# Macaron network: convolution, multi-head and strided attention, softmax-gated experts

A Trainium2 kernel in raw Bass, and a series of changes to it. Each change is traced through the code, then its result is given.

Sixteen units, two for each of eight sequences of 512 rows by 128 features, pass through normalisation, convolution, attention over 16 heads and eight softmax-gated experts, with a strided attention stage between the two halves. Every engine's program calls `run` over iterations -1 to 17; inside an iteration `walk` steps through 64 ticks and at each tick serves up to four overlapping units, in the order `2, 1, 0, -1`. Only semaphores order the engines, and `Unit.count(per_unit, k)` turns a unit number into a threshold. The PSUM bank `misc` is shared by many steps: before writing it the tensor engine calls `wait_misc`, which finds the preceding entry of `misc_uses` and waits for its release. The experts start at T 112 and pass 32 blocks per unit through `hid_ps`, a two-slot `hid`, and `hidh` and `hidl` rings of `RING = 4` slots.

## The inputs

The reference program's inputs, by name, type and shape:

~~~text
L0_attn_x: float32 [8, 512, 128]
L0_attn_Wq: float32 [128, 128]
L0_attn_bq: float32 [128]
L0_attn_Wk: float32 [128, 128]
L0_attn_bk: float32 [128]
L0_attn_Wv: float32 [128, 128]
L0_attn_bv: float32 [128]
L0_attn_Wo: float32 [128, 128]
L0_attn_bo: float32 [128]
L0_ffn_conv_w: float32 [128, 128, 3]
L0_ffn_conv_b: float32 [128]
L0_ffn_wqkv: float32 [384, 128]
L0_ffn_bqkv: float32 [384]
L0_ffn_wo: float32 [128, 128]
L0_ffn_bo: float32 [128]
L0_ffn_ln1_g: float32 [128]
L0_ffn_ln1_b: float32 [128]
L0_ffn_gate_w: float32 [128, 8]
L0_ffn_gate_b: float32 [8]
L0_ffn_w1: float32 [8, 128, 512]
L0_ffn_b1: float32 [8, 512]
L0_ffn_w2: float32 [8, 512, 128]
L0_ffn_b2: float32 [8, 128]
L0_ffn_ln2_g: float32 [128]
L0_ffn_ln2_b: float32 [128]
~~~

## The kernel

This version passes the check below. Parts that the changes do not touch are left out, as marked.

~~~python
from contextlib import ExitStack
import numpy as np
import concourse.bass as bass
from concourse import mybir
ALU = mybir.AluOpType
ACT = mybir.ActivationFunctionType
AX = mybir.AxisListType
F32 = mybir.dt.float32
F32R = mybir.dt.float32r
BF16 = mybir.dt.bfloat16
B, S, D = 8, 512, 128
H, DH = 16, 8
E, FF = 8, 512
TC = S // 128
FC = FF // 128
G, HG = 4, 4
SEG, DIL = 64, 4
EPS = 1e-5
SCALE = float(DH) ** -0.5
UNITS = 2 * B
PART_OF_ROW = ((0, 0, 0, 1, 1, 2), (0, 1, 2, 0, 1, 0))
PAIRS = len(PART_OF_ROW[0])
SCORE_ROWS = 96
MAX_ROW = 96
ALL_ROWS = 128
TICKS = 64
P2_AT = 24
PV_LAG = 5
EXPERTS_AT = 112
DOWN_LAG = 5
RING = 4
GATE_RING = 4
MID_FIRST = 6
class Unit:
    def __init__(self, number, parity):
        self.n, self.parity = number, parity
    def count(self, per_unit, k):
        return per_unit * self.n + k
def wait(eng, sem, value):
    if isinstance(value, int) and value <= 0:
        return
    eng.wait_ge(sem, value)
def macaron(nc, x, Wq, bq, Wk, bk, Wv, bv, Wo, bo, conv_w, conv_b, wqkv, bqkv, wo, bo2, ln1_g, ln1_b,
            gate_w, gate_b, w1, b1, w2, b2, ln2_g, ln2_b, out):
    with ExitStack() as ctx:
        def sb(name, shape, dt=F32):
            return ctx.enter_context(nc.sbuf_tensor(name, shape, dt))
        def psum(name):
            return ctx.enter_context(nc.psum_tensor(name, [128, 512], F32))
        def sem(name):
            return ctx.enter_context(nc.semaphore(name))
        score1 = [psum("score1a"), psum("score1b")]
        score2 = [psum("score2a"), psum("score2b")]
        ctx_ps = psum("ctx_ps")
        hid_ps = psum("hid_ps")
        y_ps = psum("y_ps")
        misc = psum("misc")
# ... lines 58 to 65 left out
        NV = E * FC + 8 + E
# ... lines 67 to 83 left out
        V = [sb(f"V{p}", [128, TC, H, DH + 1]) for p in range(2)]
# ... lines 85 to 95 left out
        gateT = sb("gateT", [E, S])
        hid = sb("hid", [128, 2, S])
        hidh, hidl = sb("hidh", [128, RING, S], F32R), sb("hidl", [128, RING, S], F32R)
        gate_b128 = sb("gate_b128", [128, GATE_RING, S])
        gated = sb("gated", [128, S])
# ... lines 101 to 105 left out
        NSG = S // SEG
# ... lines 107 to 112 left out
        mws = stage[:, 6 * D:9 * D].rearrange("p (j i) -> p j i", j=3)
        wo_raw = stage[:, 9 * D:10 * D]
        vec_rows = stage[0:NV, 10 * D:11 * D]
        dram = [nc.dram_tensor(f"{n}_dram", [3, H, DH, S], BF16).ap() for n in ("q_parts", "k_parts")]
        stream = nc.dram_tensor("stream_dram", [B, S, D], F32).ap()
        gate_dram = nc.dram_tensor("gate_dram", [E, S], F32).ap()
        s = {}
        for n in """
            ld_x ld_vec ld_small ld_conv ld_qkv ld_wo ld_mid ld_bc
            zero_v pack_zero ident0 ident_ready held_dve held_sp heads0 heads1 heads_ready mask_ready g2_half
            set_vT set_cols set_cT set_ch set_cl set_qT set_qh set_ql set_wv set_oT set_wo set_mh set_ml
            set_wh set_wl
            f_bn f_mv f_ve f_rs c_bn c_mv c_ve c_rs e_bn e_mv e_ve e_rs m_bn m_mv m_ve m_rs
            f_xn f_xT f_xh f_xl f_conv f_c f_ch f_cl f_qk f_p1 f_r1 f_p2 f_p3 f_v f_vs parts_out pack_in
            a_s1 a_max a_nmT a_m1 a_r1 a_m2 a_m3 a_m_in a_s2 a_exp a_pv a_ctx a_ctxT a_rden a_norm
            c_cT c_cTs c_x1 c_x1p c_xn c_xnT c_x1h c_x1f c_x1l gate_out gate_in
            c_gate f_in e_in e_stored m_in m_in2 m_stored c_lg c_gmax c_lg2 c_eg c_gsum c_ginv c_pr c_prT c_prTs
            h_mm h_hi h_full h_lo y_mm y_gated y_acc
            e_T e_t e_zn e_zg e_zb e_x
            m_xn m_xT m_xh m_xl m_q m_mq m_k m_qk m_s m_max m_sc m_ex m_sum m_inv m_wt m_w m_v m_o m_out m_t
            m_x
        """.split():
            assert n not in s, n
            s[n] = sem(n)
        def col(k):
            return cols[:, k:k + 1]
        def chunk(ap, c):
            return ap[:, c * 128:(c + 1) * 128]
        def rows_of(dram, b):
            at = dram[b:b + 1] if isinstance(b, int) else dram[bass.ds(b, 1)]
            return at.rearrange("a (c p) d -> p (a c) d", p=128)
        def chunks(tile):
            return tile[:].rearrange("p (c d) -> p c d", c=TC)
        s["ld_w"] = [sem(f"ld_w{k}") for k in range(GATE_RING)]
        LAST_UNIT = UNITS - 1
        misc_uses = sorted(
            [(17 + 16 * g - TICKS * b, b, "a_m3r", 4, g + 1) for g, b in ((0, 0), (1, 0), (2, 0), (3, 1))]
            + [(44 + 16 * g - TICKS * b, b, "a_norm", 4, g + 1) for g, b in ((0, 0), (1, 0), (2, 1), (3, 1))]
            + [(31, 1, "c_cTs", 1, 1), (34, 1, "c_x1p", 1, 1), (46, 1, "c_x1f", 1, 1), (48, 1, "c_lg", 1, 1),
               (53, 1, "c_prTs", 1, 1), (55, 2, "e_t", 1, 1)]
            + [(26, -1, "f_xl", 1, 1), (36, -1, "f_cl", 1, 1), (38, -1, "f_r1", 2, 1), (41, -1, "f_r1", 2, 2),
               (58, -1, "f_vs", 1, 1)]
            + [(8, "mid", "m_xl", 1, 1), (10, "mid", "m_mq", 1, 1), (14, "mid", "m_qk", 1, 1),
               (18, "mid", "m_sc", 1, 1), (22, "mid", "m_o", 1, 1), (24, "mid", "m_t", 1, 1)],
            key=lambda use: use[0])
        assert len({use[0] for use in misc_uses}) == len(misc_uses)
        def in_iteration(i0, back):
            if back == "mid":
                return MID_FIRST <= i0 < MID_FIRST + B
            return 0 <= i0 - back <= LAST_UNIT
        def wait_misc(pe, tick, i, i0):
            before = [(t, b, n, per, k, 0) for t, b, n, per, k in misc_uses if t < tick]
            earlier = [(t, b, n, per, k, 1) for t, b, n, per, k in misc_uses]
            for t, b, n, per, k, ago in reversed(earlier + before):
                if in_iteration(i0 - ago, b):
                    u = i - ago - (MID_FIRST if b == "mid" else b)
                    name = "a_r1" if n == "a_m3r" else n
                    wait(pe, s[name], per * u + k)
                    return
            wait(pe, s["set_mh"], 1)
            wait(pe, s["set_wo"], 1)
        def run(eng, iteration):
            for i in (-1, 0, 1):
                iteration(i, i % 2, i)
            for a, b in ((2, MID_FIRST), (MID_FIRST, MID_FIRST + B)):
                with eng.Fori(a, b, 2) as r:
                    iteration(r, 0, a + 2)
                    iteration(r + 1, 1, a + 3)
            for i in (14, 15, 16, 17):
                iteration(i, i % 2, i)
        def walk(i, parity, i0, unit_tick, mid_tick=None):
            for t in range(TICKS):
                if mid_tick and in_iteration(i0, "mid"):
                    mid_tick(t, Unit(i - MID_FIRST, parity), i, i0)
                for back in (2, 1, 0, -1):
                    if in_iteration(i0, back):
                        unit_tick(t + TICKS * back, Unit(i - back, (parity - back) % 2), t, i, i0)
        def staged(k):
            return gate_b128[:, k % GATE_RING, :], s["ld_w"][k % GATE_RING], 16 * (k // GATE_RING + 1)
        def split_of(k):
            if k < E:
                return [w[:, k * FF:(k + 1) * FF] for w in (w1h, w1l)]
            return [w[:, (k - E) * FC:(k - E + 1) * FC, :].rearrange("p f d -> p (f d)") for w in (w2h, w2l)]
        SPLIT_EVERY = TICKS // (2 * E)
        NM_AT = {17 + 16 * g: g for g in range(G)}
        CTX_AT = {44 + 16 * g: g for g in range(G)}
        LOADS_AT = {-16: 0, -6: 1, 9: 2, 25: 3}
        block = ctx.enter_context(nc.Block())
        @block.sync
        def _(sp):
            def load(dst, src, name):
                sp.dma_start(dst, src).then_inc(s[name], 16)
            def row(v):
                return v.rearrange("(a n) -> a n", a=1)
            for r in range(0, E):
                load(vec_rows[r * FC:(r + 1) * FC, :], b1[r].rearrange("(f p) -> f p", p=128), "ld_vec")
            load(vec_rows[V_CONV:V_CONV + 1, :], row(conv_b), "ld_vec")
            load(vec_rows[V_BQ:V_BQ + 2, :], bqkv[0:2 * D].rearrange("(a n) -> a n", a=2), "ld_vec")
            for k, v in ((V_G1, ln1_g), (V_B1, ln1_b), (V_MBQ, bq), (V_MBK, bk), (V_MBV, bv))[0:5]:
                load(vec_rows[k:k + 1, :], row(v), "ld_vec")
            load(vec_rows[V_B2:V_B2 + E, :], b2, "ld_vec")
            load(conv_raw, conv_w, "ld_conv")
# ... lines 215 to 225 left out
            def wait_sp(sem, value):
                wait(sp, sem, value)
                sp.sem_inc(s["held_sp"], 1)
            def tick(T, u, t, i, i0):
# ... lines 230 to 257 left out
                for half, at in ((0, 119), (1, 150)):
                    if T == at:
                        es = slice(half * GATE_RING, (half + 1) * GATE_RING)
                        wait_sp(s["gate_out"], u.count(16, 16))
                        wait_sp(s["y_gated"], u.count(8, half * GATE_RING))
                        if i0 < 2:
                            sp.wait_ge(s["set_wl"], 2 * E)
# ... lines 265 to 284 left out
            def ended_mids(i, i0):
                return i - MID_FIRST + 1 if i0 < MID_FIRST + B else B
            def mid(t, b, i, i0):
                if t == 0:
                    wait_sp(s["e_stored"], (b.n + 1) * 16)
                    wait_sp(s["m_out"], b.count(1, 0))
                    sp.dma_start(chunks(m_xn), rows_of(out, b.n % B)).then_inc(s["m_in"], 16)
                if t == 20:
                    wait_sp(s["e_stored"], (i - 2) * 16)
                    sp.dma_start(chunks(resid), rows_of(out, b.n % B)).then_inc(s["m_in2"], 16)
                if t == 27:
                    wait_sp(s["m_x"], b.count(1, 1))
                    sp.dma_start(rows_of(stream, b.n % B), chunks(resid)).then_inc(s["m_stored"], 16)
# ... lines 298 to 301 left out
        def _(pool):
# ... lines 303 to 319 left out
            def load_expert(k):
                src = w1[k] if k < E else w2[k - E].rearrange("(f p) d -> p f d", p=128)
                dst, loaded, _ = staged(k)
                if k >= E:
                    dst = dst.rearrange("p (f d) -> p f d", f=FC)
                if k >= GATE_RING:
                    pool.wait_ge(s["set_wl"], k + 1 - GATE_RING)
                pool.dma_start(dst, src).then_inc(loaded, 16)
            for k in range(GATE_RING):
                load_expert(k)
            def inv_std(key, n):
                _, mv, ve, rs = ln[key]
                wait(pool, s[f"{key}_mv"], n + 1)
                pool.tensor_tensor(ve[:], mv[:, :, 1], eps_t[:], ALU.add).then_inc(s[f"{key}_ve"], 1)
                wait(pool, s[f"{key}_ve"], n + 1)
                pool.tensor_tensor(ve[:], ve[:], minus_half[:], ALU.pow).then_inc(s[f"{key}_rs"], 1)
            def per_chunk(v):
                return v[:].unsqueeze(1).to_broadcast([128, TC, D])
            def tick(T, u, t, i, i0):
                if i0 == 0 and T == t and t % SPLIT_EVERY == 1 and t // SPLIT_EVERY + GATE_RING < 2 * E:
                    load_expert(t // SPLIT_EVERY + GATE_RING)
                if T == 22 - TICKS:
                    inv_std("f", u.n)
                if T == 100:
                    inv_std("c", u.n)
                m = T - EXPERTS_AT - 1
                if 0 <= m < 64 and m % 2 == 0:
                    n = m // 2
                    wait(pool, s["h_hi"], u.count(32, n + 1))
                    wait(pool, s["y_mm"], u.count(32, n + 1 - RING))
                    pool.tensor_tensor(hidl[:, n % RING, :], hid[:, n % 2, :], hidh[:, n % RING, :].bitcast(F32),
                                       ALU.subtract).then_inc(s["h_lo"], 1)
                m = T - EXPERTS_AT - 12
                if 0 <= m < 64 and m % 8 == 0:
                    e = m // 8
                    wait(pool, s["y_gated"], u.count(8, e + 1))
                    wait(pool, s["y_acc"], u.count(8, e))
                    ya = yacc[u.parity]
                    pool.tensor_tensor(ya[:], ya[:], gated[:], ALU.add).then_inc(s["y_acc"], 1)
                if T == 185:
                    inv_std("e", u.n)
                if T == 187:
                    wait(pool, s["e_zn"], u.count(1, 1))
                    wait(pool, s["g2_half"], 2)
                    pool.tensor_tensor(zn[:].rearrange("p (c d) -> p c d", c=TC),
                                       zn[:].rearrange("p (c d) -> p c d", c=TC), per_chunk(g2_b), ALU.mult)\
                        .then_inc(s["e_zg"], 1)
                    wait(pool, s["e_zg"], u.count(1, 1))
                    pool.tensor_tensor(zn[:].rearrange("p (c d) -> p c d", c=TC),
                                       zn[:].rearrange("p (c d) -> p c d", c=TC), per_chunk(b2_b), ALU.add)\
                        .then_inc(s["e_zb"], 1)
            def mid(t, b, i, i0):
                if t == 4:
                    inv_std("m", b.n)
            run(pool, lambda i, p, i0: walk(i, p, i0, tick, mid))
        @block.scalar
        def _(act):
# ... lines 377 to 383 left out
            def tick(T, u, t, i, i0):
                if i0 == 0 and T == t and t % SPLIT_EVERY == 0:
                    k = t // SPLIT_EVERY
                    src, loaded, value = staged(k)
# ... lines 388 to 396 left out
                if T == 36 - TICKS:
                    wait(act, s["f_conv"], u.count(1, 1))
                    wait(act, s["f_qk"], u.count(2, 0))
                    act.activation(ch[:], misc[:], ACT.Identity, bias=col(V_CONV)).then_inc(s["f_ch"], 1)
                    wait(act, s["c_x1"], u.n - 1)
                    act.activation(conv[u.parity][:], misc[:], ACT.Identity, bias=col(V_CONV))\
                        .then_inc(s["f_c"], 1)
                for k, at, bias in ((0, 38 - TICKS, V_BQ), (1, 41 - TICKS, V_BK)):
                    if T == at:
                        wait(act, s["f_qk"], u.count(2, k + 1))
                        wait(act, s["parts_out"], u.count(32, 0))
                        act.activation(parts[k][:, 0, :], misc[:], ACT.Identity, bias=col(bias))\
                            .then_inc(s["f_p1"], 1)
                    if T == at + 1:
# ... lines 411 to 435 left out
                    act.activation(ctxT[:], misc[:], ACT.Copy).then_inc(s["c_cTs"], 1)
                if T == 110:
                    wait(act, s["c_xnT"], u.count(1, 1))
                    wait(act, s["h_mm"], u.count(32, 0))
                    act.activation(x1h[:], misc[:], ACT.Identity, bias=col(V_B1), scale=col(V_G1))\
                        .then_inc(s["c_x1h"], 1)
                if T == 113:
                    wait(act, s["c_lg2"], u.count(1, 1))
                    act.activation(eg[:], lg2[:], ACT.Exp).then_inc(s["c_eg"], 1)
                if T == 117:
                    wait(act, s["c_prT"], u.count(1, 1))
                    wait(act, s["gate_out"], u.count(16, 0))
                    act.activation(gateT[:], misc[0:E, :], ACT.Copy).then_inc(s["c_prTs"], 1)
                m = T - EXPERTS_AT
                if 0 <= m < 64 and m % 2 == 0:
                    n = m // 2
                    wait(act, s["h_mm"], u.count(32, n + 1))
                    wait(act, s["h_lo"], u.count(32, n - 1))
                    act.activation(hid[:, n % 2, :], hid_ps[:], ACT.Relu, bias=col(n)).then_inc(s["h_full"], 1)
                if T == 183:
                    wait(act, s["e_T"], u.count(1, 1))
                    if i0 < UNITS + 1:
                        wait(act, s["c_xnT"], u.n + 2)
                    act.activation(zn[:], misc[:], ACT.Copy).then_inc(s["e_t"], 1)
            def mid(t, b, i, i0):
                if t == 8:
                    wait(act, s["m_xT"], b.count(1, 1))
                    wait(act, s["f_conv"], i + 1)
                    act.activation(mxh, misc[:], ACT.Copy).then_inc(s["m_xh"], 1)
                if t == 10:
                    wait(act, s["m_q"], b.count(1, 1))
                    act.activation(mq[:], misc[:], ACT.Identity, bias=col(V_MBQ)).then_inc(s["m_mq"], 1)
                if t == 19:
                    wait(act, s["m_sc"], b.count(1, 1))
                    act.activation(m_xn[:], m_xn[:], ACT.Exp, scale=SCALE).then_inc(s["m_ex"], 1)
            def iteration(i, p, i0):
                if i0 == 0:
                    act.wait_ge(s["set_oT"], 1)
                    act.wait_ge(s["set_ml"], 1)
                walk(i, p, i0, tick, mid)
            run(act, iteration)
        @block.vector
        def _(dve):
# ... lines 479 to 490 left out
            dve.tensor_tensor(cwl[:].rearrange("p j o -> p (j o)"), misc[:, 0:3 * D],
                              cwh[:].bitcast(F32).rearrange("p j o -> p (j o)"), ALU.subtract)\
                .then_inc(s["set_cl"], 1)
            dve.wait_ge(s["set_qh"], 1)
            dve.tensor_tensor(qkl[:].rearrange("p j o -> p (j o)"), misc[:, 0:2 * D],
                              qkh[:].bitcast(F32).rearrange("p j o -> p (j o)"), ALU.subtract)
            dve.tensor_copy(wvT[:], misc[:, 2 * D:3 * D]).then_inc(s["set_ql"], 1)
            dve.wait_ge(s["set_oT"], 1)
            dve.tensor_copy(woT[:], misc[:, 0:D]).then_inc(s["set_wo"], 1)
            dve.wait_ge(s["set_mh"], 1)
            dve.tensor_tensor(mwl[:], mws, mwh[:].bitcast(F32), ALU.subtract).then_inc(s["set_ml"], 1)
            dve.wait_ge(s["heads_ready"], 1)
            dve.tensor_reduce(dil_mask[:], heads8[:].rearrange("p (a r d) -> p r a d", r=DIL, d=DH), AX.XY,
                              ALU.max).then_inc(s["mask_ready"], 1)
            dve.wait_ge(s["ld_bc"], 16 * 6)
            def moments(key, n, src):
                st, mv, _, _ = ln[key]
                for c in range(TC):
                    last = dve.bn_stats(st[:, c, :], src(c))
                last.then_inc(s[f"{key}_bn"], 1)
                wait(dve, s[f"{key}_bn"], n + 1)
                dve.sem_inc(s["held_dve"], 1)
                for c in range(TC):
                    last = dve.bn_aggr(mv[:, c, :], st[:, c, :])
                last.then_inc(s[f"{key}_mv"], 1)
            def normalise(key, n, dst, src, done):
                _, mv, rs, _ = ln[key]
                wait(dve, s[f"{key}_rs"], n + 1)
                for c in range(TC):
                    last = dve.tensor_scalar(chunk(dst, c), src(c), mv[:, c, 0:1], rs[:, c:c + 1],
                                             ALU.subtract, ALU.mult)
                last.then_inc(s[done], 1)
            def tick(T, u, t, i, i0):
                if i0 == 0 and T == t and t % SPLIT_EVERY == 0:
                    k = t // SPLIT_EVERY
                    high, low = split_of(k)
                    dve.wait_ge(s["set_wh"], k + 1)
                    dve.tensor_tensor(low, staged(k)[0], high.bitcast(F32), ALU.subtract).then_inc(s["set_wl"], 1)
                m = T - EXPERTS_AT - 1
                if 0 <= m < 64 and m % 2 == 0:
                    n = m // 2
                    wait(dve, s["h_full"], u.count(32, n + 1))
                    wait(dve, s["y_mm"], u.count(32, n + 1 - RING))
                    dve.tensor_copy(hidh[:, n % RING, :], hid[:, n % 2, :]).then_inc(s["h_hi"], 1)
                m = T - EXPERTS_AT - 11
                if 0 <= m < 64 and m % 8 == 0:
                    e = m // 8
                    wait(dve, s["y_mm"], u.count(32, 4 * e + 4))
                    wait(dve, s["gate_in"], u.count(32, 16 * (e // GATE_RING + 1)))
                    wait(dve, s["y_acc"], u.count(8, e - 1))
                    dve.scalar_tensor_tensor(out=gated[:], in0=y_ps[:], scalar=col(V_B2 + e),
                                             in1=gate_b128[:, e % GATE_RING, :], op0=ALU.add, op1=ALU.mult)\
                        .then_inc(s["y_gated"], 1)
                if T == 184:
                    wait(dve, s["e_t"], u.count(1, 1))
                    moments("e", u.n, lambda c: chunk(zn, c))
                if T == 186:
                    normalise("e", u.n, zn, lambda c: chunk(zn, c), "e_zn")
                if T == 190:
                    wait(dve, s["e_zb"], u.count(1, 1))
                    wait(dve, s["e_in"], u.count(16, 16))
# ... lines 552 to 560 left out
                if T in NM_AT:
                    g = NM_AT[T]
                    wait(dve, s["a_m1"], u.count(4, g + 1))
                    dve.tensor_tensor(m_rest[:], misc[0:HG * TC, 0:128], m_parts[:, 0, :], ALU.subtract)\
                        .then_inc(s["a_r1"], 1)
                if T - 1 in NM_AT:
                    g = NM_AT[T - 1]
                    wait(dve, s["a_m2"], u.count(4, g + 1))
                    dve.tensor_tensor(m_parts[:, 2, :], m_rest[:], m_parts[:, 1, :], ALU.subtract)\
                        .then_inc(s["a_m3"], 1)
                if T in CTX_AT:
# ... lines 572 to 584 left out
                                      misc[:].rearrange("p (c d) -> p c d", c=TC),
                                      bo_b[:].unsqueeze(1).to_broadcast([128, TC, D]), ALU.add)\
                        .then_inc(s["c_x1p"], 1)
                if T == 99:
                    wait(dve, s["c_x1p"], u.count(1, 1))
                    moments("c", u.n, lambda c: chunk(x1n, c))
                if T == 101:
                    normalise("c", u.n, x1n, lambda c: chunk(x1n, c), "c_xn")
                if T == 110:
                    wait(dve, s["c_x1h"], u.count(1, 1))
                    wait(dve, s["e_T"], u.n - 1)
                    dve.tensor_scalar(yacc[u.parity][:], misc[:], col(V_G1), col(V_B1), ALU.mult, ALU.add)\
                        .then_inc(s["c_x1f"], 1)
                if T == 111:
                    wait(dve, s["c_x1f"], u.count(1, 1))
                    dve.tensor_tensor(x1l[:], yacc[u.parity][:], x1h[:].bitcast(F32), ALU.subtract)\
                        .then_inc(s["c_x1l"], 1)
                if T == 112:
                    wait(dve, s["c_gate"], u.count(1, 1))
                    dve.tensor_tensor(lg[:], misc[:, 0:TC * E].rearrange("p (c e) -> p c e", c=TC),
                                      gb_b[:].unsqueeze(1).to_broadcast([128, TC, E]), ALU.add)\
                        .then_inc(s["c_lg"], 1)
                    wait(dve, s["c_lg"], u.count(1, 1))
                    dve.tensor_reduce(gmax[:], lg[:], AX.X, ALU.max).then_inc(s["c_gmax"], 1)
                    wait(dve, s["c_gmax"], u.count(1, 1))
                    dve.tensor_tensor(lg2[:], lg[:], gmax[:].unsqueeze(2).to_broadcast([128, TC, E]),
                                      ALU.subtract).then_inc(s["c_lg2"], 1)
                if T == 114:
                    wait(dve, s["c_eg"], u.count(1, 1))
                    dve.tensor_reduce(gsum[:], eg[:], AX.X, ALU.add).then_inc(s["c_gsum"], 1)
                    wait(dve, s["c_gsum"], u.count(1, 1))
                    dve.reciprocal(ginv[:], gsum[:]).then_inc(s["c_ginv"], 1)
                    wait(dve, s["c_ginv"], u.count(1, 1))
                    dve.tensor_tensor(gate[u.parity][:], eg[:], ginv[:].unsqueeze(2).to_broadcast([128, TC, E]),
                                      ALU.mult).then_inc(s["c_pr"], 1)
                if T == 21 - TICKS:
                    wait(dve, s["f_in"], u.count(16, 16))
                    moments("f", u.n, lambda c: chunk(f_xn, c))
                if T == 23 - TICKS:
                    normalise("f", u.n, f_xn, lambda c: chunk(f_xn, c), "f_xn")
                if T == 26 - TICKS:
                    wait(dve, s["f_xh"], u.count(1, 1))
                    dve.tensor_tensor(xl[:, 1:S + 1], misc[:], xh[:, 1:S + 1].bitcast(F32), ALU.subtract)\
                        .then_inc(s["f_xl"], 1)
                if T == 36 - TICKS:
                    wait(dve, s["f_c"], u.count(1, 1))
                    dve.scalar_tensor_tensor(out=cl[:], in0=misc[:], scalar=col(V_CONV),
                                             in1=ch[:].bitcast(F32), op0=ALU.add, op1=ALU.subtract)\
                        .then_inc(s["f_cl"], 1)
                for k, at, bias in ((0, 38 - TICKS, V_BQ), (1, 41 - TICKS, V_BK)):
                    if T == at:
                        wait(dve, s["f_p1"], u.count(2, k + 1))
                        wait(dve, s["f_p3"], u.count(2, k))
                        dve.scalar_tensor_tensor(out=rest[:], in0=misc[:], scalar=col(bias),
                                                 in1=parts[k][:, 0, :], op0=ALU.add, op1=ALU.subtract)\
                            .then_inc(s["f_r1"], 1)
                    if T == at + 1:
                        wait(dve, s["f_p2"], u.count(2, k + 1))
                        dve.tensor_tensor(parts[k][:, 2, :], rest[:], parts[k][:, 1, :], ALU.subtract)\
                            .then_inc(s["f_p3"], 1)
                if T == 58 - TICKS:
                    wait(dve, s["f_v"], u.count(1, 1))
                    wait(dve, s["a_pv"], (u.n - 1) * 16)
# ... lines 648 to 651 left out
            def by_offset(ap):
                return ap.rearrange("p (n s r) -> p n r s", n=NSG, r=DIL)
            def over_steps(v):
                return v[:].unsqueeze(3).to_broadcast([128, NSG, DIL, SEG // DIL])
            def mid(t, b, i, i0):
# ... lines 657 to 661 left out
                if t == 8:
                    wait(dve, s["m_xh"], b.count(1, 1))
                    dve.tensor_tensor(mxl, misc[:], mxh.bitcast(F32), ALU.subtract).then_inc(s["m_xl"], 1)
                if t == 14:
                    wait(dve, s["m_k"], b.count(1, 1))
                    wait(dve, s["m_mq"], b.count(1, 1))
                    dve.scalar_tensor_tensor(out=mq[:], in0=misc[:], scalar=col(V_MBK), in1=mq[:],
                                             op0=ALU.add, op1=ALU.mult).then_inc(s["m_qk"], 1)
                if t == 18:
                    wait(dve, s["m_s"], b.count(1, 1))
                    dve.tensor_reduce(mmax[:], by_offset(misc[:]), AX.X, ALU.max).then_inc(s["m_max"], 1)
                    wait(dve, s["m_max"], b.count(1, 1))
                    dve.tensor_tensor(by_offset(m_xn[:]), by_offset(misc[:]), over_steps(mmax), ALU.subtract)\
                        .then_inc(s["m_sc"], 1)
                if t == 20:
# ... lines 677 to 688 left out
                if t == 22:
                    wait(dve, s["m_v"], b.count(1, 1))
                    wait(dve, s["m_w"], b.count(1, 1))
                    dve.scalar_tensor_tensor(out=m_xn[:], in0=misc[:], scalar=col(V_MBV), in1=m_xn[:],
                                             op0=ALU.add, op1=ALU.mult).then_inc(s["m_o"], 1)
                if t == 24:
# ... lines 695 to 705 left out
        def _(pe):
            def three(dst, hi, lo, rhi, rlo, start=True, stop=True):
                pe.matmul(dst, hi, rhi, start=start, stop=False)
                pe.matmul(dst, hi, rlo, start=False, stop=False)
                return pe.matmul(dst, lo, rhi, start=False, stop=stop)
# ... lines 711 to 728 left out
            def tick(T, u, t, i, i0):
# ... lines 730 to 748 left out
                if T == 58 - TICKS:
                    wait_misc(pe, t, i, i0)
                    wait(pe, s["f_c"], u.count(1, 1))
                    for c in range(TC):
                        last = pe.matmul(chunk(misc, c), chunk(conv[p], c), wvT[:], start=True, stop=True)
# ... lines 754 to 768 left out
                    wait(pe, s["a_norm"], u.count(4, 4))
                    for c in range(TC):
                        last = pe.transpose(chunk(misc, c), ctxs[:, c, :, :].rearrange("p h d -> p (h d)"), ident[:])
                    last.then_inc(s["c_cT"], 1)
                if T == 98:
                    wait_misc(pe, t, i, i0)
                    wait(pe, s["c_cTs"], u.count(1, 1))
                    for c in range(TC):
                        pe.matmul(chunk(misc, c), chunk(ctxT, c), woT[:], start=True, stop=False)
                        last = pe.matmul(chunk(misc, c), chunk(conv[p], c), ident[:], start=False, stop=True)
                    last.then_inc(s["c_x1"], 1)
                if T == 110:
                    wait_misc(pe, t, i, i0)
                    wait(pe, s["c_xn"], u.count(1, 1))
                    for c in range(TC):
                        last = pe.transpose(chunk(misc, c), chunk(x1n, c), ident[:])
                    last.then_inc(s["c_xnT"], 1)
                if T == 112:
                    wait_misc(pe, t, i, i0)
                    for c in range(TC):
                        last = pe.matmul(misc[:, c * E:(c + 1) * E], chunk(yacc[p], c), gws[:], start=True, stop=True)
                    last.then_inc(s["c_gate"], 1)
                if T == 117:
                    wait_misc(pe, t, i, i0)
                    wait(pe, s["c_pr"], u.count(1, 1))
                    for c in range(TC):
                        last = pe.transpose(misc[0:E, c * 128:(c + 1) * 128], gate[p][:, c, :], ident[:])
                    last.then_inc(s["c_prT"], 1)
                if T == 183:
                    wait_misc(pe, t, i, i0)
                    wait(pe, s["y_acc"], u.count(8, 8))
                    for c in range(TC):
                        last = pe.transpose(chunk(misc, c), chunk(yacc[p], c), ident[:])
                    last.then_inc(s["e_T"], 1)
                if P2_AT <= T < P2_AT + 64:
# ... lines 804 to 818 left out
                k = T - P2_AT - PV_LAG
                if 0 <= k < 64 and k % HG == 0:
                    n = k // HG
                    g, kc = divmod(n, TC)
# ... lines 823 to 829 left out
                        last = pe.matmul(ctx_ps[32 * j:32 * j + DH + 1, :], V[p][:, kc, g * HG + j, :],
                                         probs[:, n % 2, j, :], start=(kc == 0), stop=(kc == TC - 1))
                    last.then_inc(s["a_pv"], 1)
                m = T - EXPERTS_AT
                if 0 <= m < 64 and m % 2 == 0:
                    n = m // 2
                    if n == 0:
                        wait(pe, s["c_x1l"], u.count(1, 1))
                    if i0 < 2:
                        wait(pe, s["set_wl"], E)
                    wait(pe, s["h_full"], u.count(32, n))
                    w = slice(n * 128, (n + 1) * 128)
                    three(hid_ps[:], w1h[:, w], w1l[:, w], x1h[:], x1l[:]).then_inc(s["h_mm"], 1)
                m = T - EXPERTS_AT - DOWN_LAG
                if 0 <= m < 64 and m % 2 == 0:
                    n = m // 2
                    e, f = divmod(n, FC)
                    wait(pe, s["h_lo"], u.count(32, n + 1))
                    if f == 0:
                        wait(pe, s["y_gated"], u.count(8, e))
                        if i0 < 2:
                            wait(pe, s["set_wl"], 2 * E)
                    three(y_ps[:], w2h[:, n, :], w2l[:, n, :], hidh[:, n % RING, :], hidl[:, n % RING, :],
                          start=(f == 0), stop=(f == FC - 1)).then_inc(s["y_mm"], 1)
            def mid(t, b, i, i0):
                if t == 8:
                    wait_misc(pe, t, i, i0)
                    wait(pe, s["m_xn"], b.count(1, 1))
                    for c in range(TC):
                        last = pe.transpose(chunk(misc, c), chunk(m_xn, c), ident[:])
                    last.then_inc(s["m_xT"], 1)
                for k, at, done in ((0, 10, "m_q"), (1, 14, "m_k"), (2, 22, "m_v")):
                    if t == at:
                        wait_misc(pe, t, i, i0)
                        wait(pe, s["m_xl"], b.count(1, 1))
# ... lines 865 to 876 left out
_INS = ["L0_attn_x", "L0_attn_Wq", "L0_attn_bq", "L0_attn_Wk", "L0_attn_bk", "L0_attn_Wv", "L0_attn_bv",
# ... lines 878 to 880 left out
def kernel(**inputs):
    import concourse.bacc as bacc
    from concourse.bass_utils import run_bass_kernel_spmd
    nc = bacc.Bacc("TRN2", target_bir_lowering=False, num_devices=1)
    arrays, args = {}, []
    for name in _INS:
        a = np.ascontiguousarray(inputs[name])
        arrays[f"in_{name}"] = a
        args.append(nc.dram_tensor(f"in_{name}", a.shape, mybir.dt.from_np(a.dtype), kind="ExternalInput").ap())
    args.append(nc.dram_tensor("out", (B, S, D), F32, kind="ExternalOutput").ap())
    macaron(nc, *args)
    return run_bass_kernel_spmd(nc, [arrays], core_ids=[0]).results[0]["out"]
~~~

## The check

Each version is built for the chip and then run in the instruction-level simulator with its race detector on. The run must end, and the outputs must be finite and agree with the reference within bounds. A version can fail by a data race (a PSUM bank conflict among them), a semaphore race, a deadlock, NaN or inf, wrong values, a read of memory that it has not written, or a refusal by the build. The simulator fills memory that was never written with NaN and refuses most reads of bytes that still belong to an earlier tile.

## Change 1, to the kernel above

This one passes the check and is taken as given; a later change starts from it.

~~~diff
--- before.py
+++ after.py
@@ -194,6 +194,11 @@
                 return [w[:, k * FF:(k + 1) * FF] for w in (w1h, w1l)]
             return [w[:, (k - E) * FC:(k - E + 1) * FC, :].rearrange("p f d -> p (f d)") for w in (w2h, w2l)]
         SPLIT_EVERY = TICKS // (2 * E)
+        def hidden_rest(eng, u, n):
+            wait(eng, s["h_full"], u.count(32, n + 1))
+            wait(eng, s["y_mm"], u.count(32, n + 1 - RING))
+            eng.tensor_tensor(hidl[:, n % RING, :], hid[:, n % 2, :], hidh[:, n % RING, :].bitcast(F32),
+                              ALU.subtract).then_inc(s[f"h_lo{n % 2}"], 1)
         NM_AT = {17 + 16 * g: g for g in range(G)}
         CTX_AT = {44 + 16 * g: g for g in range(G)}
         LOADS_AT = {-16: 0, -6: 1, 9: 2, 25: 3}
~~~

## Change 2, on top of change 1

~~~diff
--- before.py
+++ after.py
@@ -127,7 +127,7 @@
             a_s1 a_max a_nmT a_m1 a_r1 a_m2 a_m3 a_m_in a_s2 a_exp a_pv a_ctx a_ctxT a_rden a_norm
             c_cT c_cTs c_x1 c_x1p c_xn c_xnT c_x1h c_x1f c_x1l gate_out gate_in
             c_gate f_in e_in e_stored m_in m_in2 m_stored c_lg c_gmax c_lg2 c_eg c_gsum c_ginv c_pr c_prT c_prTs
-            h_mm h_hi h_full h_lo y_mm y_gated y_acc
+            h_mm h_hi h_full h_lo0 h_lo1 y_mm y_gated y_acc
             e_T e_t e_zn e_zg e_zb e_x
             m_xn m_xT m_xh m_xl m_q m_mq m_k m_qk m_s m_max m_sc m_ex m_sum m_inv m_wt m_w m_v m_o m_out m_t
             m_x
@@ -348,12 +348,8 @@
                 if T == 100:
                     inv_std("c", u.n)
                 m = T - EXPERTS_AT - 1
-                if 0 <= m < 64 and m % 2 == 0:
-                    n = m // 2
-                    wait(pool, s["h_hi"], u.count(32, n + 1))
-                    wait(pool, s["y_mm"], u.count(32, n + 1 - RING))
-                    pool.tensor_tensor(hidl[:, n % RING, :], hid[:, n % 2, :], hidh[:, n % RING, :].bitcast(F32),
-                                       ALU.subtract).then_inc(s["h_lo"], 1)
+                if 0 <= m < 64 and m % 4 == 2:
+                    hidden_rest(pool, u, m // 2)
                 m = T - EXPERTS_AT - 12
                 if 0 <= m < 64 and m % 8 == 0:
                     e = m // 8
@@ -455,7 +451,9 @@
                 if 0 <= m < 64 and m % 2 == 0:
                     n = m // 2
                     wait(act, s["h_mm"], u.count(32, n + 1))
-                    wait(act, s["h_lo"], u.count(32, n - 1))
+                    wait(act, s["y_mm"], u.count(32, n + 1 - RING))
+                    act.activation(hidh[:, n % RING, :], hid_ps[:], ACT.Relu, bias=col(n)).then_inc(s["h_hi"], 1)
+                    wait(act, s[f"h_lo{n % 2}"], u.count(16, n // 2))
                     act.activation(hid[:, n % 2, :], hid_ps[:], ACT.Relu, bias=col(n)).then_inc(s["h_full"], 1)
                 if T == 183:
                     wait(act, s["e_T"], u.count(1, 1))
@@ -532,11 +530,8 @@
                     dve.wait_ge(s["set_wh"], k + 1)
                     dve.tensor_tensor(low, staged(k)[0], high.bitcast(F32), ALU.subtract).then_inc(s["set_wl"], 1)
                 m = T - EXPERTS_AT - 1
-                if 0 <= m < 64 and m % 2 == 0:
-                    n = m // 2
-                    wait(dve, s["h_full"], u.count(32, n + 1))
-                    wait(dve, s["y_mm"], u.count(32, n + 1 - RING))
-                    dve.tensor_copy(hidh[:, n % RING, :], hid[:, n % 2, :]).then_inc(s["h_hi"], 1)
+                if 0 <= m < 64 and m % 4 == 0:
+                    hidden_rest(dve, u, m // 2)
                 m = T - EXPERTS_AT - 11
                 if 0 <= m < 64 and m % 8 == 0:
                     e = m // 8
@@ -604,7 +599,7 @@
                     wait(dve, s["c_x1f"], u.count(1, 1))
                     dve.tensor_tensor(x1l[:], yacc[u.parity][:], x1h[:].bitcast(F32), ALU.subtract)\
                         .then_inc(s["c_x1l"], 1)
-                if T == 112:
+                if T == 113:
                     wait(dve, s["c_gate"], u.count(1, 1))
                     dve.tensor_tensor(lg[:], misc[:, 0:TC * E].rearrange("p (c e) -> p c e", c=TC),
                                       gb_b[:].unsqueeze(1).to_broadcast([128, TC, E]), ALU.add)\
@@ -849,7 +844,7 @@
                 if 0 <= m < 64 and m % 2 == 0:
                     n = m // 2
                     e, f = divmod(n, FC)
-                    wait(pe, s["h_lo"], u.count(32, n + 1))
+                    wait(pe, s[f"h_lo{n % 2}"], u.count(16, n // 2 + 1))
                     if f == 0:
                         wait(pe, s["y_gated"], u.count(8, e))
                         if i0 < 2:
~~~

The change has the scalar engine write `hidh` from `hid_ps`, splits the `hidl` subtraction between vector and pool with `h_lo0` and `h_lo1`, and moves the logits to T 113. Two things are to be checked: whether the waits on `y_mm`, `h_full`, `h_lo0` and `h_lo1` order every reuse of `hidh`, `hid` and `hidl`, and whether the logits' new place leaves no circular wait through `misc`.

For block n the scalar engine waits `y_mm` >= 32u + n - 3 before writing `hidh` slot n % 4. That count covers the down matmuls of block n - 4, which had themselves waited for that block's subtraction. It writes `hid` slot n % 2 after `h_lo0` or `h_lo1` reaches 16u + n // 2, so block n - 2 has been subtracted. Vector takes even n and pool odd n, 16 increments each per unit. `hidden_rest` waits `h_full` >= 32u + n + 1; the Trainium skill's page "PSUM — Partial Sum Buffer" gives the scalar queue as strict FIFO, so the `hidh` write precedes `h_full`. Its `y_mm` wait frees the `hidl` slot. All three buffers are ordered.

At tick 48 `wait_misc` selects `(46, 1, "c_x1f", 1, 1)`, raised by vector at T 110. The gate matmul follows, then the n = 0 up matmul, which needs `c_x1l` from T 111. Vector at T 113 runs `hidden_rest` for n = 0, then the logits. `h_full` and `c_gate` both come from T 112 work, and the scalar's `h_lo0` count of 16u and `y_mm` count of 32u - 3 were completed at the preceding unit's T 173, tick 45. No wait circles back.

Verdict: it passes the check.

Result: the version passed the check.

## Change 3, on top of change 2

~~~diff
--- before.py
+++ after.py
@@ -155,7 +155,6 @@
             + [(8, "mid", "m_xl", 1, 1), (10, "mid", "m_mq", 1, 1), (14, "mid", "m_qk", 1, 1),
                (18, "mid", "m_sc", 1, 1), (22, "mid", "m_o", 1, 1), (24, "mid", "m_t", 1, 1)],
             key=lambda use: use[0])
-        assert len({use[0] for use in misc_uses}) == len(misc_uses)
         def in_iteration(i0, back):
             if back == "mid":
                 return MID_FIRST <= i0 < MID_FIRST + B
@@ -599,7 +598,7 @@
                     wait(dve, s["c_x1f"], u.count(1, 1))
                     dve.tensor_tensor(x1l[:], yacc[u.parity][:], x1h[:].bitcast(F32), ALU.subtract)\
                         .then_inc(s["c_x1l"], 1)
-                if T == 113:
+                if T == 112:
                     wait(dve, s["c_gate"], u.count(1, 1))
                     dve.tensor_tensor(lg[:], misc[:, 0:TC * E].rearrange("p (c e) -> p c e", c=TC),
                                       gb_b[:].unsqueeze(1).to_broadcast([128, TC, E]), ALU.add)\
~~~

The change removes the assertion that the ticks in `misc_uses` are distinct and moves the vector engine's logits block from T 113 to T 112. Two things are to be checked: whether the entries of `misc_uses` still give `wait_misc` one unambiguous previous use at each tick, and whether the vector engine's wait on `c_gate` at T 112 can be met without later vector work.

The entries of `misc_uses` are untouched. They work out to 25 ticks: 1, 8, 10, 12, 14, 17, 18, 22, 24, 26, 28, 31, 33, 34, 36, 38, 41, 44, 46, 48, 49, 53, 55, 58 and 60. All differ, so the deleted `assert` held and emitted no instruction. The sorted order is unique, and `wait_misc` still finds a single preceding use.

For the gate matmul at T 112, tick 48, that use is `(46, 1, "c_x1f", 1, 1)`, a wait for `c_x1f` >= u + 1. The vector engine raises it at T 110, after writing the `yacc` that the matmul reads. So `c_gate` needs vector work from T 110, already ahead of the wait in the vector queue, and the wait at T 112 is met.

The logits then read `misc` and raise `c_lg`, which the entry `(48, 1, "c_lg", 1, 1)` makes the release for a use at tick 49. `hidden_rest` for n = 0 follows at T 113; its `h_full` depends on the up matmul behind the gate matmul, with `c_x1l` from T 111.

Verdict: it passes the check.

Result: the version passed the check.

## Change 4, on top of change 2

~~~diff
--- before.py
+++ after.py
@@ -530,8 +530,11 @@
                     dve.wait_ge(s["set_wh"], k + 1)
                     dve.tensor_tensor(low, staged(k)[0], high.bitcast(F32), ALU.subtract).then_inc(s["set_wl"], 1)
                 m = T - EXPERTS_AT - 1
-                if 0 <= m < 64 and m % 4 == 0:
-                    hidden_rest(dve, u, m // 2)
+                if 0 <= m < 64 and m % 2 == 0:
+                    n = m // 2
+                    wait(dve, s["h_full"], u.count(32, n + 1))
+                    wait(dve, s["y_mm"], u.count(32, n + 1 - RING))
+                    dve.tensor_copy(hidh[:, n % RING, :], hid[:, n % 2, :]).then_inc(s["h_hi"], 1)
                 m = T - EXPERTS_AT - 11
                 if 0 <= m < 64 and m % 8 == 0:
                     e = m // 8
@@ -599,7 +602,7 @@
                     wait(dve, s["c_x1f"], u.count(1, 1))
                     dve.tensor_tensor(x1l[:], yacc[u.parity][:], x1h[:].bitcast(F32), ALU.subtract)\
                         .then_inc(s["c_x1l"], 1)
-                if T == 113:
+                if T == 112:
                     wait(dve, s["c_gate"], u.count(1, 1))
                     dve.tensor_tensor(lg[:], misc[:, 0:TC * E].rearrange("p (c e) -> p c e", c=TC),
                                       gb_b[:].unsqueeze(1).to_broadcast([128, TC, E]), ALU.add)\
~~~

The change replaces the vector engine's `hidden_rest` call with a copy of `hid` into `hidh` for every n, incrementing `h_hi`, and moves the logits block to T 112. Two things are to be checked: whether `h_lo0` and `h_lo1` both still receive every increment that the tensor and scalar engines wait for, and whether all writes of `hidh` are ordered against each other and its readers.

In the version it starts from, the vector call of `hidden_rest` took even n and raised `h_lo0` 16 times per unit. The diff removes that call, while pool's `m % 4 == 2` gives odd n only, hence `h_lo1`. In unit 0 the tensor engine's down matmul n = 0 waits `h_lo0` >= 1 at T 117 and the scalar engine's n = 2 waits `h_lo0` >= 1 at T 116. Those increments are gone, so both would stay parked.

An earlier step breaks first. The scalar engine's n = 0 and n = 1 need `h_lo` counts of 0, so it writes `hidh` slots 0 and 1 and `h_full` reaches 2. At T 115 pool's `hidden_rest` for n = 1 reads `hidh` slot 1, and the new `dve.tensor_copy` writes that same slot.

Both wait `h_full` >= 2; both `y_mm` thresholds are 1 + 1 - 4 = -2, on which `wait` returns. The copy does not wait for `h_lo1`, nor pool for `h_hi`. One event releases both, so the write of `hidh` races with the read before the queues stop.

Verdict: it fails with a data race.

Result: the version failed with a data race.

~~~text
RaceCondition: Single-core race (core 0)
WRITE(hidh) without proper synchronization with prior op READ(hidh) which is Pool instruction #39, but this WRITE is only synchronized with Pool instructions through #38.
Prior Instruction I-1674 :  PL TensorTensor wait:S[h_full]>=2 out=[dt.float32r@hidl_set+512:[[2048, 128], [1, 512]]] in=[dt.float32@hid_set+512:[[1024, 128], [1, 512]], dt.float32@hidh_set+512:[[2048, 128], [1, 512]]] op=AluOpType.subtract  update:S[h_lo1]++1
Current Instruction I-7728 : DVE TensorCopy wait:S[h_full]>=2 out=[dt.float32r@hidh_set+512:[[2048, 128], [1, 512]]] in=[dt.float32@hid_set+512:[[1024, 128], [1, 512]]]  update:S[h_hi]++1
~~~

## Change 5, on top of change 2

~~~diff
--- before.py
+++ after.py
@@ -599,7 +599,7 @@
                     wait(dve, s["c_x1f"], u.count(1, 1))
                     dve.tensor_tensor(x1l[:], yacc[u.parity][:], x1h[:].bitcast(F32), ALU.subtract)\
                         .then_inc(s["c_x1l"], 1)
-                if T == 113:
+                if T == 112:
                     wait(dve, s["c_gate"], u.count(1, 1))
                     dve.tensor_tensor(lg[:], misc[:, 0:TC * E].rearrange("p (c e) -> p c e", c=TC),
                                       gb_b[:].unsqueeze(1).to_broadcast([128, TC, E]), ALU.add)\
~~~

The change moves the vector engine's logits block, from the wait on `c_gate` to `c_lg2`, from T 113 to T 112, ahead of its first `hidden_rest`. Two things are to be checked: whether `c_gate` can be reached at T 112 without any vector work queued behind that wait, and whether `c_lg` still follows the read of `misc` before the tensor engine's next write there.

T 112 is tick 48 of an iteration for the unit served at offset 1. There the tensor engine's `wait_misc` selects `(46, 1, "c_x1f", 1, 1)` and waits `c_x1f` >= u + 1. The vector engine raises that at T 110, after writing `yacc`, the matmul's operand. At tick 47 the preceding unit's down matmul n = 29 waits `h_lo1`, which pool raises at T 171, tick 43. The gate matmul thus asks for vector work at T 110, two ticks ahead of the logits, and `c_gate` is met with nothing queued behind the wait.

`c_lg` is attached to the `tensor_tensor` that reads `misc`, so it fires on that read's completion, one increment per unit. For a use at tick 49, `wait_misc` selects `(48, 1, "c_lg", 1, 1)` and asks for `c_lg` >= u + 1. The read therefore still ends before the next write.

`hidden_rest` for n = 0 now comes after the logits, at T 113. It waits `h_full` >= 32u + 1, raised through the up matmul at T 112 and the scalar engine's two activations at T 112, which do not wait for T 113.

Verdict: it passes the check.

Result: the version passed the check.

## Change 6, on top of change 2

~~~diff
--- before.py
+++ after.py
@@ -599,7 +599,7 @@
                     wait(dve, s["c_x1f"], u.count(1, 1))
                     dve.tensor_tensor(x1l[:], yacc[u.parity][:], x1h[:].bitcast(F32), ALU.subtract)\
                         .then_inc(s["c_x1l"], 1)
-                if T == 113:
+                if T == 112:
                     wait(dve, s["c_gate"], u.count(1, 1))
                     dve.tensor_tensor(lg[:], misc[:, 0:TC * E].rearrange("p (c e) -> p c e", c=TC),
                                       gb_b[:].unsqueeze(1).to_broadcast([128, TC, E]), ALU.add)\
@@ -627,7 +627,7 @@
                     dve.tensor_tensor(xl[:, 1:S + 1], misc[:], xh[:, 1:S + 1].bitcast(F32), ALU.subtract)\
                         .then_inc(s["f_xl"], 1)
                 if T == 36 - TICKS:
-                    wait(dve, s["f_c"], u.count(1, 1))
+                    wait(dve, s["f_ch"], u.count(1, 1))
                     dve.scalar_tensor_tensor(out=cl[:], in0=misc[:], scalar=col(V_CONV),
                                              in1=ch[:].bitcast(F32), op0=ALU.add, op1=ALU.subtract)\
                         .then_inc(s["f_cl"], 1)
@@ -783,7 +783,7 @@
                     for c in range(TC):
                         last = pe.transpose(chunk(misc, c), chunk(x1n, c), ident[:])
                     last.then_inc(s["c_xnT"], 1)
-                if T == 112:
+                if T == 113:
                     wait_misc(pe, t, i, i0)
                     for c in range(TC):
                         last = pe.matmul(misc[:, c * E:(c + 1) * E], chunk(yacc[p], c), gws[:], start=True, stop=True)
~~~

The change moves the logits block to T 112, moves the tensor engine's gate matmul to T 113, and makes the `cl` computation wait on `f_ch` instead of `f_c`. Two things are to be checked: whether the `misc` use that `wait_misc` selects before the gate matmul can complete without `c_gate`, and whether `f_cl` still implies that the scalar engine's read of `misc` for `conv` has finished.

The gate matmul now stands at T 113, tick 49. `wait_misc` takes the last entry below that tick, `(48, 1, "c_lg", 1, 1)`, and waits `c_lg` >= u + 1 for the same unit. The vector block at T 112 raises `c_lg` only after waiting `c_gate` >= u + 1, which the gate matmul raises. With both counts at u, each side waits for the other: a deadlock, due for unit 0 in iteration 1.

A second fault comes earlier. In iteration -1, tick 36, the scalar engine reads `misc` into `ch` and raises `f_ch`. Its wait on `c_x1` has value -1 and returns, so it reads `misc` again into `conv[u.parity]`, raising `f_c`. The vector engine now waits only `f_ch` >= 1 and reads `misc` as `in0`. Nothing orders the two reads, and `f_cl` no longer implies `f_c`.

`misc` holds 512 fp32 per partition, one 2 KiB bank. The Trainium skill's page "PSUM — Partial Sum Buffer" counts two engines' simultaneous reads of one bank and quadrant as a collision with wrong data. `run` takes iteration -1 before 1, so this conflict is met first.

Verdict: it fails with a data race.

Result: the version failed with a data race.

~~~text
PsumBankConflict: PSUM bank conflict (core 0): DVE READ(misc) and the earlier Activation READ(misc) both use PSUM bank 7, partitions 0-31, and nothing orders them: the earlier instruction is Activation instruction #6 and engine DVE is only synchronized with Activation instructions through #5. Two engines may not access one 2048-byte PSUM bank within the same 32-partition quadrant at the same time, reads included and whether or not their bytes overlap (here partitions 0-127 on Activation and 0-127 on DVE): the bank is one single-ported RAM per partition and the hardware does not arbitrate. On trn2 the NEFF runs to completion and NRT reports TRAINIUM_NC_ERROR_TYPE_PSUM_COLLISION (NRT_EXEC_COMPLETED_WITH_ERR, code 1004), a colliding read can return corrupted data and a colliding Activation or DVE write is mostly dropped; measured for every pairing of a PE write, an Activation read or write and a DVE read or write in one block, clean across quadrants and across banks. Order the two with a semaphore wait, or put them on different banks. (neuron-cc's scheduler fences such pairs, in a pass concourse does not run; Tile serializes the accesses to each PSUM bank.)
[cut]
~~~
